# A change to a kernel

A Trainium2 kernel in raw Bass. Each change is traced through the code before it is run; then its result is given, and at the end why.

## The inputs

From the reference program:

~~~python
kernel_name = 'mk_rec_standalone_d1_rec_r8_2bf238'
_drawn_inputs = setup_inputs
def setup_inputs(seed: int=0):
    np.random.seed(seed)
    _w = jnp.asarray
    def _rec_inputs():
        import jax
        import jax.numpy as jnp
        _rk = jax.random.key(seed)
        r_behavior_emb = -0.000161372 + 0.999968 * jax.random.normal(jax.random.fold_in(_rk, 1), (512, 200, 128), jnp.float32)
        r_candidate_emb = 0.00222621 + 0.99962 * jax.random.normal(jax.random.fold_in(_rk, 2), (512, 128), jnp.float32)
        return (r_behavior_emb, r_candidate_emb)
    r_behavior_emb, r_candidate_emb = _rec_inputs()
    def _L0_rec_setup():
        import jax, jax.numpy as jnp
        import numpy as np
        B, S, E = (512, 200, 128)
        ATT_H, MLP_H = (128, 256)
        def _glorot(key, shape):
            fan_in, fan_out = (shape[0], shape[1])
            lim = np.sqrt(6.0 / (fan_in + fan_out)).astype(np.float32)
            return jax.random.uniform(key, shape, jnp.float32, -lim, lim)
        key = jax.random.key(seed)
        ks = jax.random.split(key, 10)
        return {'behavior_emb': jax.random.normal(ks[0], (B, S, E), jnp.float32), 'candidate_emb': jax.random.normal(ks[1], (B, E), jnp.float32), 'fc1_w': _glorot(ks[2], (2 * E, ATT_H)), 'fc1_b': jnp.zeros((ATT_H,), jnp.float32), 'fc2_w': _glorot(ks[3], (ATT_H, 1)), 'fc2_b': jnp.zeros((1,), jnp.float32), 'mlp1_w': _glorot(ks[4], (2 * E, MLP_H)), 'mlp1_b': jnp.zeros((MLP_H,), jnp.float32), 'mlp2_w': _glorot(ks[5], (MLP_H, 1)), 'mlp2_b': jnp.zeros((1,), jnp.float32)}
    _L0_rec_all = _L0_rec_setup()
    _L0_rec_in = {k: v for k, v in _L0_rec_all.items() if k in ('fc1_w', 'fc1_b', 'fc2_w', 'fc2_b', 'mlp1_w', 'mlp1_b', 'mlp2_w', 'mlp2_b')}
    del _L0_rec_all
    return {'r_behavior_emb': r_behavior_emb, 'r_candidate_emb': r_candidate_emb, 'L0_rec_fc1_w': _L0_rec_in['fc1_w'], 'L0_rec_fc1_b': _L0_rec_in['fc1_b'], 'L0_rec_fc2_w': _L0_rec_in['fc2_w'], 'L0_rec_fc2_b': _L0_rec_in['fc2_b'], 'L0_rec_mlp1_w': _L0_rec_in['mlp1_w'], 'L0_rec_mlp1_b': _L0_rec_in['mlp1_b'], 'L0_rec_mlp2_w': _L0_rec_in['mlp2_w'], 'L0_rec_mlp2_b': _L0_rec_in['mlp2_b']}
def setup_inputs(seed=0):
    import zlib
    import numpy as np
    out = dict(_drawn_inputs(seed))
    spreads = {'L0_rec_fc1_b': (0.0, 0.8), 'L0_rec_mlp1_b': (0.0, 0.1)}
    factors = {}
    for name, (base, spread) in spreads.items():
        noise = np.random.default_rng([zlib.crc32(name.encode()), seed]).standard_normal(out[name].shape)
        drawn = base * np.exp(spread * noise) if base else spread * noise
        out[name] = jnp.asarray(drawn.astype(out[name].dtype))
    for name, factor in factors.items():
        out[name] = (out[name] * factor).astype(out[name].dtype)
    return out
~~~

## The kernel

This version passes the check below. Parts that the changes do not touch are left out, as marked.

~~~python
from contextlib import ExitStack
import concourse.bass as bass
from concourse import mybir
F32 = mybir.dt.float32
F32R = mybir.dt.float32r
ALU = mybir.AluOpType
ACT = mybir.ActivationFunctionType
AX = mybir.AxisListType
P = 128
PARTS = 8
ROWS = P // PARTS
Q = 32
GROUPS = P // Q
HALF = GROUPS // 2
EACH = Q // PARTS
TILES = 25
WIDTH = TILES * Q
BANK = 512
RUN = 5
RUNS = TILES // RUN
WHOLE_TILES = TILES - TILES % GROUPS
X_BUFS = 4
XT_BUFS = 4
Z_BUFS = 3
Z_SHORT = (3, 11)
PHASE_AT = 1
WHOLE = 2
WARM_UP = 6
SHORT_WARM_UP = 25
TAIL = 4
WEIGHT_COLS = {"w_b": P, "b1": 1, "f2": 1, "b2": 1}
FIRST_COLS = {"w_c": P, "cand_t": 4 * P}
MASK_COLS = {"row_mask": 3 * ROWS, "fold": Q, "row_first": ROWS, "own_row": EACH, "same_row": P}
LATER_COLS = {"w_mlp": 4 * P, "b_mlp": 2, "w_out": 2, "b_out": 1}
def rotation(n, short):
    count = X_BUFS * GROUPS
    slots = list(range(n))
    for g in range(n, 2 * count):
        by_age = sorted(range(n), key=lambda b: max(i for i, used in enumerate(slots) if used == b))
        slots.append(by_age[1 if g % count in short else 0])
    assert slots[:count] == slots[count:]
    used = [next(d for d in range(1, count) if slots[count + g - d] == slots[g]) for g in range(count)]
    return slots[:count], used
Z_SLOTS, Z_BACK = rotation(Z_BUFS, Z_SHORT)
def attention_pooling_kernel(nc, behavior, behavior_t, cand_rest, weights_1, first, masks, later, out):
    B, S, E = behavior.shape
    H = P
    assert E == P and S == PARTS * TILES
    CHUNKS = B // ROWS
    NB = B // P
    assert NB == 4
    assert CHUNKS % X_BUFS == 0 and X_BUFS == XT_BUFS == GROUPS == 4
    PART_CHUNKS = [(0, CHUNKS - TAIL), (CHUNKS - TAIL, CHUNKS)]
    CAND_PARTS = [(0, 1), (1, NB)]
    behavior_v = behavior.rearrange("(c r) (a t) e -> c (r a) (t e)", r=ROWS, a=PARTS)
    with ExitStack() as ctx:
        def sb(name, shape, dt=F32):
            return ctx.enter_context(nc.sbuf_tensor(name, shape, dt))
        def sem(name):
            return ctx.enter_context(nc.semaphore(name))
        x = [sb(f"x{i}", [P, TILES * E]) for i in range(X_BUFS)]
        xt = [sb(f"xt{i}", [P, GROUPS, WIDTH]) for i in range(XT_BUFS)]
# ... lines 63 to 74 left out
        weight_sums = sb("weight_sums", [P, CHUNKS])
        pooled4 = sb("pooled4", [P, P])
        pooled_t = sb("pooled_t", [P, 2 * ROWS + B])
        weights_1_sb = sb("weights_1_sb", [P, sum(WEIGHT_COLS.values())])
        first_sb = sb("first_sb", [P, sum(FIRST_COLS.values())])
        masks_sb = sb("masks_sb", [P, sum(MASK_COLS.values())])
        later_sb = sb("later_sb", [P, sum(LATER_COLS.values())])
        def part_of(tile, cols, name):
            names = list(cols)
            at = sum(cols[n] for n in names[:names.index(name)])
            return tile[:, at:at + cols[name]]
        w_b, b1, f2, b2 = (part_of(weights_1_sb, WEIGHT_COLS, n) for n in WEIGHT_COLS)
        w_c, cand_t = (part_of(first_sb, FIRST_COLS, n) for n in FIRST_COLS)
        row_mask, fold, row_first, own_row, same_row = (part_of(masks_sb, MASK_COLS, n) for n in MASK_COLS)
        w_mlp, b_mlp, w_out, b_out = (part_of(later_sb, LATER_COLS, n) for n in LATER_COLS)
        w_mlp = w_mlp.rearrange("p (n h) -> p n h", n=2)
        pair_half = [slice(0, ROWS), slice(ROWS, 2 * ROWS)]
        row_mask = row_mask[:, ROWS:2 * ROWS]
        w_hi = sb("w_hi", [P, H], F32R)
        w_lo = sb("w_lo", [P, H], F32R)
        zeros = sb("zeros", [P, Q])
        f2_col = sb("f2_col", [P, Q])
        ones = sb("ones", [P, P])
        neg_bias = sb("neg_bias", [P, B])
        bias = sb("bias", [P, B])
        neg_f2 = sb("neg_f2", [P, 1])
        bias_f2 = sb("bias_f2", [P, B])
        shift_sel = sb("shift_sel", [P, CHUNKS, EACH])
        shift = sb("shift", [P, CHUNKS])
        inv_sums = sb("inv_sums", [P, CHUNKS])
        inv_sel = xt[0][:, 0, 0:B].rearrange("p (c r) -> p c r", r=ROWS)
        pooled_n = xt[1][:, 0, 0:B]
        z_all = xt[2][:, 0:2, 0:B]
        logit = sb("logit", [P, 2, B // GROUPS])
        quarter = [(b - a) * ROWS // GROUPS for a, b in PART_CHUNKS]
        z_ps = [ctx.enter_context(nc.psum_tensor(f"z_ps{i}", [P, 2 * BANK], F32)) for i in range(Z_BUFS)]
        s_ps = ctx.enter_context(nc.psum_tensor("s_ps", [P, BANK], F32))
        u_ps = ctx.enter_context(nc.psum_tensor("u_ps", [P, BANK], F32))
        end_z = [z_ps[Z_SLOTS[(X_BUFS - 1) * GROUPS + g]] for g in (1, 2, 3)]
        assert len({Z_SLOTS[(X_BUFS - 1) * GROUPS + g] for g in (1, 2, 3)}) == 3
        end_banks = [[z[:, 0:BANK], z[:, BANK:2 * BANK]] for z in end_z]
        last_pair_ps = end_banks[0][0]
        inverse_ps = [end_banks[0][1], end_banks[2][0]]
        mlp_ps = [end_banks[1], [s_ps[:, :], u_ps[:, :]]]
        logit_ps = [end_banks[2][1], inverse_ps[0]]
        xt_piece = [sem(f"xt_piece{i}") for i in range(GROUPS - 1)]
        xt_loaded = [sem(f"xt_loaded{i}") for i in range(XT_BUFS)]
        x_loaded = [sem(f"x_loaded{i}") for i in range(X_BUFS)]
        xt_half = sem("xt_half")
        x_half = sem("x_half")
        weights_1_loaded = sem("weights_1_loaded")
# ... lines 126 to 145 left out
        relu_made = sem("relu_made")
        scores_done = sem("scores_done")
        softmax_step = sem("softmax_step")
        weights_made = sem("weights_made")
        rows_cleared = sem("rows_cleared")
        masked = sem("masked")
        last_masked = sem("last_masked")
        warm = sem("warm")
        pooled_done = sem("pooled_done")
        pooled4_copied = sem("pooled4_copied")
        pooled_t_done = sem("pooled_t_done")
        pooled_t_copied = sem("pooled_t_copied")
        mlp_step = [sem(f"mlp_step{i}") for i in range(2)]
        row_sums_done = sem("row_sums_done")
        inv_done = sem("inv_done")
        z_all_done = sem("z_all_done")
        z_all_relu = [sem(f"z_all_relu{i}") for i in range(2)]
        logit_done = sem("logit_done")
        logit_made = sem("logit_made")
        stored = sem("stored")
        PAIR_STEPS = 7
        FIRST = 4
        LAST = CHUNKS - 1
        LAST_RUN = 13
        def periods(body, turns):
            def run(eng):
                for c in range(FIRST):
                    body(c, c % X_BUFS, c)
                with eng.Fori(0, turns) as turn:
                    for j in range(FIRST, FIRST + X_BUFS):
                        body(turn * X_BUFS + j, j % X_BUFS, FIRST)
                for c in range(FIRST + turns * X_BUFS, CHUNKS):
                    body(c, c % X_BUFS, LAST if c == LAST else FIRST)
            return run
        def loads(c, q):
            return (c + (X_BUFS - q)) * (16 // X_BUFS)
        def pair_steps(c):
            return c * PAIR_STEPS
        def z_view(q, g):
            return z_ps[Z_SLOTS[q * GROUPS + g]]
        def beside_z(q, g):
            return z_view(q, g)[:, WIDTH:WIDTH + 2 * ROWS]
        def score_runs(buf):
            return scores[:, buf, :].rearrange("p (t r) -> p r t", r=Q)[:, 0:RUNS, :]
        def pair_runs():
            return scores[:, :, :].rearrange("p c (t r) -> p c r t", r=Q)[:, :, 0:RUNS, :]
        def xh_of(q, g):
            return xh[g if g < 2 or q % 2 == 0 else g + 2]
        def hidden_of(q, g):
            if q % 2 == 0 and g < 2:
                return hidden_first[q // 2][g]
            return hidden_rest[g - 2 if q % 2 == 0 else g + 2]
        def hidden_free(c, q, g):
            return c - 3 if q % 2 == 0 and g < 2 else c - 1
# ... lines 200 to 211 left out
            def load_transposed(c, buf):
                if buf is None:
                    buf = c
                elif isinstance(c, int) and c < XT_BUFS + WHOLE:
                    sp.wait_ge(z_done, (c - XT_BUFS + 1) * GROUPS)
                else:
                    sp.wait_ge(xl_made, (c - XT_BUFS + 1 - WHOLE) * GROUPS)
                sp.dma_start(xt[buf][:, :, :], behavior_t[c, :, :, :]).then_inc(xt_loaded[buf], 16)
            def load(c, buf):
                if buf is None:
                    buf = c
                else:
                    sp.wait_ge(pooled_done, c + (1 - X_BUFS))
                sp.dma_start(x[buf][:, :], behavior_v[c, :, :]).then_inc(x_loaded[buf], 16)
# ... lines 226 to 255 left out
        def _(pool):
            nc.gpsimd.memset(ones[:, :], 1.0).then_inc(ones_made, 1)
            for buf in range(2):
                nc.gpsimd.memset(weights_by_row[buf][:, :, :], 0.0).then_inc(rows_cleared, 1)
            nc.gpsimd.memset(pooled4[:, :], 0.0).then_inc(pooled4_copied, 2)
            pool.wait_ge(rows_cleared, 2)
            pool.wait_ge(masks_loaded, 16)
            def mask_weights(c, buf, early, last):
                pool.wait_ge(weights_made, c + 1)
                if not last:
                    pool.wait_ge(xl_made, (c - buf + 3 - WHOLE) * GROUPS + (2 + buf))
                if not early:
                    pool.wait_ge(pooled_done, c - 1)
                nc.gpsimd.tensor_tensor(
                    weights_by_row[buf][:, :, pair_half[buf]],
                    weights[buf][:, :].unsqueeze(2).to_broadcast([P, TILES, ROWS]),
                    row_mask.unsqueeze(1).to_broadcast([P, TILES, ROWS]), ALU.mult).then_inc(masked, 1)
            for c in range(2):
                mask_weights(c, c, True, False)
# ... lines 275 to 279 left out
        def _(act):
            act.dma_start(weights_1_sb[:, :], weights_1).then_inc(weights_1_loaded, 16)
            act.dma_start(first_sb[:, 0:2 * P], first).then_inc(first_loaded, 16)
            act.wait_ge(setup_step, 1)
            nc.scalar.copy(part_max[:, :], zeros[:, :]).then_inc(part_max_cleared, 1)
            act.wait_ge(weights_1_loaded, 16)
            nc.scalar.copy(w_hi[:, :], w_b).then_inc(w_hi_made, 1)
            nc.scalar.mul(neg_f2[:, :], f2, -1.0).then_inc(neg_f2_made, 1)
            def high_half(c, q, g, loaded, early):
                if loaded is not None:
                    act.wait_ge(loaded[0], loaded[1])
                if not early:
                    act.wait_ge(z_done, c * GROUPS + (g + 1 - (GROUPS if g < 2 else 2 * GROUPS)))
                nc.scalar.copy(xh_of(q, g)[:, :], xt[q][:, g, :]).then_inc(xh_made, 1)
            def exponents(c, buf, steps, early):
                act.wait_ge(softmax_step, steps)
                if not early:
                    act.wait_ge(masked, c - 1)
                nc.scalar.activation(weights[buf][:, :].rearrange("p (r t) -> p r t", t=RUN), score_runs(buf), ACT.Exp,
                                     bias=exp_bias[buf][:, :],
                                     accum_out=weight_sums[:, bass.ds(c, 1)]).then_inc(weights_made, 1)
            def copy_pooled4(c, bank):
                act.wait_ge(pooled_done, c + 1)
                nc.scalar.copy(pooled4[:, :], bank[:, 0:P]).then_inc(pooled4_copied, 2)
            def copy_pooled_t(c, summed):
                act.wait_ge(pooled_t_done, c + 3)
                nc.scalar.copy(pooled_t[:, bass.ds((c + 1) * ROWS, 2 * ROWS)], summed).then_inc(pooled_t_copied, 2)
            def bias_times_f2():
                act.wait_ge(setup_step, 3)
                act.wait_ge(neg_f2_made, 1)
                nc.scalar.mul(bias_f2[:, :], neg_bias[:, :], neg_f2[:, :]).then_inc(bias_f2_made, 1)
            def positive_bias(part):
                a, b = (n * P for n in CAND_PARTS[part])
                act.wait_ge(setup_step, part + 2)
                nc.scalar.mul(bias[:, a:b], neg_bias[:, a:b], -1.0).then_inc(bias_made, 1)
            def biased_relu(c, q, g, phase):
                act.wait_ge(z_done, c * GROUPS + (g + 1))
                if g == 1 and phase == FIRST and q % 2 == 0:
                    copy_pooled_t(c - X_BUFS - 1, beside_z(q, g))
                if g == 1 and phase in (0, 2):
                    act.wait_ge(bias_made, phase // 2 + 1)
                if phase >= (X_BUFS if q % 2 == 0 and g == 1 else 2) and (q % 2 == 0 or g == 1):
                    act.wait_ge(scores_done, hidden_free(c, q, g))
                z = z_view(q, g)[:, 0:WIDTH].rearrange("p (t r) -> p t r", r=Q)
                for b in range(EACH):
                    mine = slice(b * PARTS, (b + 1) * PARTS)
                    op = nc.scalar.activation(hidden_of(q, g)[:, :, mine], z[:, :, mine], ACT.Relu,
                                              bias=bias[:, bass.ds(c * ROWS + g * EACH + b, 1)])
                op.then_inc(relu_made, 1)
            def relu(m):
                a, b = PART_CHUNKS[0]
                act.wait_ge(z_all_done, m + 1)
                nc.scalar.activation(z_all[:, m, a * ROWS:b * ROWS], mlp_ps[0][m][:, 0:(b - a) * ROWS], ACT.Relu,
                                     bias=b_mlp[:, m:m + 1]).then_inc(z_all_relu[0], 1)
            def period(c, q, phase):
                nq = (q + 1) % X_BUFS
                def next_half(g):
                    arrived = (xt_loaded[nq], loads(c + 1, nq)) if g == 0 else None
                    high_half(c + 1, nq, g, arrived, phase < (WHOLE if g < 2 else 2 * WHOLE - 1))
                if phase == 0:
                    positive_bias(0)
                    biased_relu(c, q, 1, phase)
                    biased_relu(c, q, 3, phase)
                    bias_times_f2()
                    positive_bias(1)
                    return
                if phase == LAST:
                    biased_relu(c, q, 1, phase)
                    biased_relu(c, q, 3, phase)
                    return
                if phase == 1:
                    biased_relu(c, q, 1, phase)
                    next_half(0)
                    next_half(1)
                    biased_relu(c, q, 3, phase)
                    next_half(2)
                    return
                if q % 2 == 1:
                    next_half(0)
                    biased_relu(c, q, 1, phase)
                    next_half(1)
                    biased_relu(c, q, 3, phase)
                    next_half(2)
                    if phase == 3:
                        exponents(0, 0, pair_steps(0) + 2 * (PAIR_STEPS - 1), True)
                        exponents(1, 1, pair_steps(0) + 2 * PAIR_STEPS, True)
                    return
                high_half(c, q, 3, None, phase == WHOLE)
                biased_relu(c, q, 1, phase)
                for g in range(GROUPS):
                    next_half(g)
                if phase > 2:
                    for n in range(2):
                        exponents(c - 2 + n, n, pair_steps(c - 2) + 2 * (PAIR_STEPS - 1 + n), False)
                    copy_pooled4(c - X_BUFS + 1, u_ps)
                biased_relu(c, q, 3, phase)
            periods(period, (CHUNKS - FIRST) // X_BUFS - 1)(act)
            copy_pooled_t(LAST - 4, u_ps[:, P:P + 2 * ROWS])
            for n in range(2):
                exponents(LAST - 1 + n, n, pair_steps(LAST - 1) + 2 * (PAIR_STEPS - 1 + n), False)
            copy_pooled4(LAST - 2, u_ps)
            copy_pooled_t(LAST - 2, u_ps[:, P:P + 2 * ROWS])
            relu(0)
            relu(1)
# ... lines 384 to 386 left out
        def _(dve):
            nc.vector.memset(zeros[:, :], 0.0).then_inc(setup_step, 1)
            dve.wait_ge(weights_1_loaded, 16)
            dve.wait_ge(setup_step, 1)
            nc.vector.tensor_copy(f2_col[:, RUNS:Q], zeros[:, RUNS:Q]).then_inc(f2_col_made, 1)
            nc.vector.tensor_copy(f2_col[:, 0:RUNS], f2.to_broadcast([P, RUNS])).then_inc(f2_col_made, 1)
            dve.wait_ge(w_hi_made, 1)
            nc.vector.tensor_tensor(w_lo[:, :], w_b, w_hi[:, :].bitcast(F32), ALU.subtract).then_inc(w_lo_made, 1)
            def negative_bias(part):
                a, b = (n * P for n in CAND_PARTS[part])
                dve.wait_ge(bias_done, part + 1)
                nc.vector.tensor_scalar(neg_bias[:, a:b], u_ps[:, a:b], b1, -1.0,
                                        ALU.add, ALU.mult).then_inc(setup_step, 1)
            def shifts():
                dve.wait_ge(shift_done, 1)
                dve.wait_ge(masks_loaded, 16)
                nc.vector.tensor_tensor(shift_sel[:, :, :],
                                        u_ps[:, 0:P].rearrange("p (c r) -> p c r", r=EACH),
                                        own_row.unsqueeze(1).to_broadcast([P, CHUNKS, EACH]),
                                        ALU.mult).then_inc(shift_step, 1)
                dve.wait_ge(shift_step, 1)
                nc.vector.reduce_sum(shift[:, :], shift_sel[:, :, :], axis=AX.X).then_inc(shift_step, 1)
                dve.wait_ge(shift_step, 2)
                nc.vector.tensor_scalar(shift[:, :], shift[:, :], b2, None, ALU.add).then_inc(shift_step, 1)
            def low_half(c, q, g):
                dve.wait_ge(xh_made, c * GROUPS + (g + 1 - WHOLE * GROUPS))
                nc.vector.tensor_tensor(xl[g][:, :], xt[q][:, g, :], xh_of(q, g)[:, :].bitcast(F32),
                                        ALU.subtract).then_inc(xl_made, 1)
            def biased_max(c, q, g, phase):
                dve.wait_ge(z_done, c * GROUPS + (g + 1))
                if phase >= (X_BUFS if q % 2 == 0 and g == 0 else 2) and (q % 2 == 0 or g == 0):
                    dve.wait_ge(scores_done, hidden_free(c, q, g))
                z = z_view(q, g)[:, 0:WIDTH].rearrange("p (t b s) -> p t b s", b=EACH, s=PARTS)
                nb = neg_bias[:, bass.ds(c * ROWS + g * EACH, EACH)].unsqueeze(1).unsqueeze(3)
                nc.vector.tensor_tensor(
                    hidden_of(q, g)[:, :, :].rearrange("p t (b s) -> p t b s", s=PARTS), z,
                    nb.to_broadcast([P, TILES, EACH, PARTS]), ALU.max).then_inc(hidden_made, 1)
            def softmax(c, step, early):
                if step == 0:
                    dve.wait_ge(scores_done, c + 2)
                    if not early:
                        dve.wait_ge(weights_made, c)
                    op = nc.vector.transpose(scores[:, :, :].rearrange("p c t -> p (c t)"), s_ps[:, 0:2 * RUN * Q])
                else:
                    dve.wait_ge(softmax_step, pair_steps(c) + 2 * step)
                if step == 1:
                    if early:
                        dve.wait_ge(part_max_cleared, 1)
                    op = nc.vector.tensor_reduce(part_max[:, 0:2], pair_runs(), axis=AX.XY, op=ALU.max)
                if step == 2:
                    op = nc.vector.transpose(part_max_t[:, :], part_max[:, :])
                if step == 3:
                    op = nc.vector.tensor_reduce(row_max_t[:, :],
                                                 part_max_t[:, :].rearrange("p (b s) -> p b s", s=PARTS),
                                                 axis=AX.X, op=ALU.max)
                if step == 4:
                    op = nc.vector.transpose(row_max[:, :].rearrange("p (b s) -> p b s", s=PARTS),
                                             row_max_t[:, :].unsqueeze(2).to_broadcast([P, EACH, PARTS]))
                if step >= 5:
                    k = step - 5
                    own = shift[:, bass.ds(c + k, 1)]
                    op = nc.vector.scalar_tensor_tensor(exp_bias[k][:, :], row_max[:, k:k + 1],
                                                        own, own, ALU.add, ALU.subtract, reverse1=True)
                op.then_inc(softmax_step, 2)
            def inverses(part, step):
                a, b = PART_CHUNKS[part]
                row_sums = inverse_ps[part]
                if step == 1:
                    dve.wait_ge(row_sums_done, part + 1)
                    op = nc.vector.reciprocal(inv_sums[:, a:b], row_sums[:, 0:b - a])
                if step == 2:
                    dve.wait_ge(mlp_step[part], 1)
                    op = nc.vector.tensor_tensor(
                        inv_sel[:, a:b, :], inv_sums[:, a:b].unsqueeze(2).to_broadcast([P, b - a, ROWS]),
                        row_first.unsqueeze(1).to_broadcast([P, b - a, ROWS]), ALU.mult)
                op.then_inc(mlp_step[part], 1)
            def normalise(part):
                a, b = PART_CHUNKS[part]
                inv = inverse_ps[part]
                dve.wait_ge(inv_done, part + 1)
                dve.wait_ge(pooled_t_copied, b + 2)
                nc.vector.tensor_tensor(pooled_n[:, a * ROWS:b * ROWS], inv[:, 0:(b - a) * ROWS],
                                        pooled_t[:, (a + 2) * ROWS:(b + 2) * ROWS], ALU.mult).then_inc(mlp_step[part], 1)
            negative_bias(0)
            dve.wait_ge(setup_step, 2)
            def period(c, q, phase):
                nq = (q + 1) % X_BUFS
                def next_low(g):
                    low_half(c + 1, nq, g)
                if phase == 0:
                    biased_max(c, q, 0, phase)
                    biased_max(c, q, 2, phase)
                    negative_bias(1)
                    return
                if phase == 2:
                    dve.wait_ge(setup_step, 3)
                biased_max(c, q, 0, phase)
                if phase == LAST:
                    low_half(c, q, 3)
                    biased_max(c, q, 2, phase)
                    return
                if phase == 1:
                    biased_max(c, q, 2, phase)
                    next_low(0)
                    next_low(1)
                    return
                if q % 2 == 1:
                    low_half(c, q, 3)
                    next_low(0)
                    biased_max(c, q, 2, phase)
                    next_low(1)
                    if phase == 3:
                        dve.wait_ge(shift_step, 3)
                        for n in range(1, PAIR_STEPS):
                            softmax(0, n, True)
                    return
                low_half(c, q, 2)
                low_half(c, q, 3)
                if phase == 2:
                    shifts()
                else:
                    for n in range(PAIR_STEPS):
                        softmax(c - 2, n, False)
                next_low(0)
                next_low(1)
                if phase == 2:
                    softmax(0, 0, True)
                biased_max(c, q, 2, phase)
                next_low(2)
            periods(period, (CHUNKS - FIRST) // X_BUFS - 1)(dve)
            def mask_last():
                buf = LAST % 2
                dve.wait_ge(weights_made, LAST + 1)
                dve.wait_ge(pooled_done, LAST - 1)
                nc.vector.tensor_tensor(
                    weights_by_row[buf][:, :, pair_half[buf]],
                    weights[buf][:, :].unsqueeze(2).to_broadcast([P, TILES, ROWS]),
                    row_mask.unsqueeze(1).to_broadcast([P, TILES, ROWS]), ALU.mult).then_inc(last_masked, 1)
            def last_relu(m):
                a, b = PART_CHUNKS[1]
                dve.wait_ge(z_all_done, 2 + m + 1)
                nc.vector.tensor_scalar(z_all[:, m, a * ROWS:b * ROWS], mlp_ps[1][m][:, 0:(b - a) * ROWS],
                                        b_mlp[:, m:m + 1], 0.0, ALU.add, ALU.max).then_inc(z_all_relu[1], 1)
            inverses(0, 1)
            inverses(0, 2)
            for n in range(PAIR_STEPS):
                softmax(LAST - 1, n, False)
            mask_last()
            normalise(0)
            inverses(1, 1)
            inverses(1, 2)
            def add_out_bias(part):
                dve.wait_ge(logit_done, part + 1)
                nc.vector.tensor_scalar(logit[:, part, 0:quarter[part]], logit_ps[part][:, 0:quarter[part]], b_out, None,
                                        ALU.add).then_inc(logit_made, 1)
            add_out_bias(0)
            normalise(1)
            last_relu(0)
            last_relu(1)
            add_out_bias(1)
        @block.tensor
        def _(pe):
            def banks_read(c, g):
                pe.wait_ge(relu_made if g % 2 else hidden_made, c * HALF + (g // 2 + 1))
            def products(c, q, g, early):
                z = z_view(q, g)
# ... lines 553 to 564 left out
                    nc.tensor.matmul(z[:, a:b], w_hi[:, :], xh_of(q, g)[:, a:b], start=True, stop=False)
                    nc.tensor.matmul(z[:, a:b], w_lo[:, :], xh_of(q, g)[:, a:b], start=False, stop=False)
                pe.wait_ge(xl_made, c * GROUPS + (g + 1 - WHOLE * GROUPS))
                for a, b in halves:
                    op = nc.tensor.matmul(z[:, a:b], w_hi[:, :], xl[g][:, a:b], start=False, stop=True)
                op.then_inc(z_done, 1)
            def score(c, q, taken):
                pe.wait_ge(hidden_made, c * HALF + HALF)
                pe.wait_ge(relu_made, c * HALF + HALF)
                if taken is not None:
                    pe.wait_ge(softmax_step, taken)
                for r in reversed(range(RUNS)):
                    rows = Q if r == RUNS - 1 else r + 1
                    for g in range(GROUPS):
                        op = nc.tensor.matmul(
                            s_ps[g * Q:g * Q + rows, q % 2 * RUN * Q:(q % 2 + 1) * RUN * Q]
                            .rearrange("p (t s) -> p t s", s=Q),
                            f2_col[:, 0:rows], hidden_of(q, g)[:, r * RUN:(r + 1) * RUN, :],
                            start=True, stop=True, tile_position=(0, g * Q))
                op.then_inc(scores_done, 1)
            def sum_tiles(c, q, bank, a, b, odd_after):
                buf = q % 2
                def tile(g, t, cols):
                    return nc.tensor.matmul(
                        bank[g * Q:(g + 1) * Q, cols], weights_by_row[buf][:, t, :],
                        x[q][:, t * E + cols.start:t * E + cols.stop], start=buf == 0 and t < GROUPS,
                        stop=buf == 1 and WHOLE_TILES - GROUPS <= t < WHOLE_TILES, tile_position=(0, g * Q))
                for t in range(a, b):
                    op = tile(t % GROUPS, t, slice(0, E))
                    if t == odd_after:
                        for last in range(WHOLE_TILES, TILES):
                            for g in range(GROUPS):
                                tile(g, last, slice(g * Q, (g + 1) * Q))
                return op
            def weighted_sum(c, q):
                pe.wait_ge(x_loaded[q], loads(c, q))
                pe.wait_ge(masked, c + 1)
                if q % 2 == 0:
                    pe.wait_ge(pooled4_copied, c + 2)
                sum_tiles(c, q, u_ps, 0, WHOLE_TILES, GROUPS - 1).then_inc(pooled_done, 1)
            def weighted_sum_alone(c):
                q = c % X_BUFS
                if q % 2 == 0:
                    pe.wait_ge(x_loaded[q], loads(c, q))
                    pe.wait_ge(relu_made, LAST * HALF + 1)
                    pe.wait_ge(masked, c + 1)
                    sum_tiles(c, q, last_pair_ps, 0, WHOLE_TILES, GROUPS - 1).then_inc(pooled_done, 1)
                else:
                    pe.wait_ge(x_half, 16)
                    pe.wait_ge(last_masked, 1)
                    sum_tiles(c, q, last_pair_ps, 0, LAST_RUN, None)
                    pe.wait_ge(x_loaded[q], loads(c, q))
                    sum_tiles(c, q, last_pair_ps, LAST_RUN, WHOLE_TILES, LAST_RUN).then_inc(pooled_done, 1)
            def transpose_sums(c, summed):
                pe.wait_ge(pooled4_copied, c + 3)
                nc.tensor.matmul(summed, pooled4[:, :], fold, start=True,
                                 stop=True).then_inc(pooled_t_done, 2)
            def shift_sums():
                pe.wait_ge(bias_f2_made, 1)
                for g in range(GROUPS):
                    op = nc.tensor.matmul(
                        u_ps[g * Q:(g + 1) * Q, 0:P].rearrange("p (c r) -> p c r", r=EACH), ones[:, 0:Q],
                        bias_f2[:, :].rearrange("p (c r) -> p c r", r=ROWS)[:, :, g * EACH:(g + 1) * EACH],
                        start=True, stop=True, tile_position=(0, g * Q))
                op.then_inc(shift_done, 1)
            def row_sums(part):
                a, b = PART_CHUNKS[part]
                pe.wait_ge(weights_made, b)
                pe.wait_ge(relu_made, LAST * HALF + part + 1)
                nc.tensor.matmul(inverse_ps[part][:, 0:b - a], same_row, weight_sums[:, a:b],
                                 start=True, stop=True).then_inc(row_sums_done, 1)
            def spread_inverses(part):
                a, b = PART_CHUNKS[part]
                pe.wait_ge(mlp_step[part], 2)
                nc.tensor.matmul(inverse_ps[part][:, 0:(b - a) * ROWS], ones[:, :],
                                 inv_sel[:, a:b, :].rearrange("p c r -> p (c r)"),
                                 start=True, stop=True).then_inc(inv_done, 1)
            def mlp_candidates(part, m):
                a, b = (n * ROWS for n in PART_CHUNKS[part])
                if part == 0 and m == 0:
                    pe.wait_ge(hidden_made, CHUNKS * HALF)
                if part == 1 and m == 0:
                    pe.wait_ge(softmax_step, pair_steps(LAST - 1) + 2)
                if part == 1 and m == 1:
                    pe.wait_ge(pooled_t_copied, LAST + 1)
                nc.tensor.matmul(mlp_ps[part][m][:, 0:b - a], w_mlp[:, 1, m * P:(m + 1) * P], cand_t[:, a:b],
                                 start=True, stop=False)
            def mlp_pooled(part, m):
                a, b = (n * ROWS for n in PART_CHUNKS[part])
                pe.wait_ge(mlp_step[part], 3)
                nc.tensor.matmul(mlp_ps[part][m][:, 0:b - a], w_mlp[:, 0, m * P:(m + 1) * P], pooled_n[:, a:b],
                                 start=False, stop=True).then_inc(z_all_done, 1)
            def logits(part):
                for m in range(2):
                    pe.wait_ge(z_all_relu[part], m + 1)
                    for g in range(GROUPS):
                        op = nc.tensor.matmul(logit_ps[part][g * Q:g * Q + 1, 0:quarter[part]], w_out[:, m:m + 1],
                                              z_all[:, m, bass.ds(PART_CHUNKS[part][0] * ROWS + g * quarter[part],
                                                                  quarter[part])],
                                              start=(m == 0), stop=(m == 1), tile_position=(0, g * Q))
                op.then_inc(logit_done, 1)
            def bias_products(part):
                a, b = (n * P for n in CAND_PARTS[part])
                pe.wait_ge([first_loaded, cand_rest_loaded][part], 16)
                if part > 0:
                    pe.wait_ge(setup_step, 2)
                nc.tensor.matmul(u_ps[:, a:b], w_c, cand_t[:, a:b], start=True, stop=True).then_inc(bias_done, 1)
            pe.wait_ge(ones_made, 1)
            for n in range(WARM_UP):
# ... lines 674 to 678 left out
            def period(c, q, phase):
                for g in range(GROUPS):
                    products(c, q, g, phase == 0 and g < Z_BUFS)
                    if phase == 0 and g == 0:
                        bias_products(0)
                    if phase == 0 and g == 3:
                        bias_products(1)
                    if phase == 1 and g == 3:
                        pe.wait_ge(w_lo_made, 1)
                        pe.wait_ge(masks_loaded, 16)
                    if phase == 3 and g == 3:
                        pe.wait_ge(shift_step, 1)
                    if g == PHASE_AT and phase >= 2 and q % 2 == 0:
                        if phase == 2:
                            shift_sums()
                            pe.wait_ge(f2_col_made, 2)
                        else:
                            transpose_sums(c - X_BUFS - 1, beside_z(q, g))
                        score(c - 2, (q - 2) % X_BUFS, None if phase == 2 else pair_steps(c - 4) + 2)
                        score(c - 1, (q - 1) % X_BUFS, None)
                        if phase > 2:
                            weighted_sum(c - 4, q)
                            weighted_sum(c - 3, (q + 1) % X_BUFS)
            periods(period, (CHUNKS - FIRST) // X_BUFS)(pe)
            pe.wait_ge(later_loaded, 16)
            row_sums(0)
            transpose_sums(LAST - 4, u_ps[:, P:P + 2 * ROWS])
            score(LAST - 1, (LAST - 1) % X_BUFS, pair_steps(LAST - 3) + 2)
            score(LAST, LAST % X_BUFS, None)
            pe.wait_ge(pooled_t_copied, LAST - 1)
            weighted_sum(LAST - 3, (LAST - 3) % X_BUFS)
            weighted_sum(LAST - 2, (LAST - 2) % X_BUFS)
            spread_inverses(0)
            for m in range(2):
                mlp_candidates(0, m)
            transpose_sums(LAST - 2, u_ps[:, P:P + 2 * ROWS])
            for m in range(2):
                mlp_candidates(1, m)
            row_sums(1)
            weighted_sum_alone(LAST - 1)
            mlp_pooled(0, 0)
            mlp_pooled(0, 1)
            spread_inverses(1)
            weighted_sum_alone(LAST)
            logits(0)
            transpose_sums(LAST, last_pair_ps[:, P:P + 2 * ROWS])
            mlp_pooled(1, 0)
            mlp_pooled(1, 1)
            logits(1)
def layout_constants():
    import numpy as np
    p = np.arange(P)[:, None]
    rows = np.arange(ROWS)[None, :]
    row_mask = p // PARTS == rows
    zeros = np.zeros_like(row_mask)
    each = [np.concatenate([zeros, row_mask, zeros], axis=1), p % Q == np.arange(Q)[None, :],
            row_mask & (p % PARTS == 0), (p // Q % 2 == 0) & (p % Q // PARTS == np.arange(EACH)[None, :]),
            p // PARTS == p.T // PARTS]
    return [m.astype(np.float32) for m in each]
def transposed_chunks(x):
    B, S, E = x.shape
    x = x.reshape(B // ROWS, GROUPS, EACH, PARTS, TILES, E)
    return x.transpose(0, 5, 1, 4, 2, 3).reshape(B // ROWS, E, GROUPS, WIDTH)
def kernel(r_behavior_emb, r_candidate_emb, L0_rec_fc1_w, L0_rec_fc1_b, L0_rec_fc2_w, L0_rec_fc2_b,
# ... lines 743 to 746 left out
    def column(v):
        v = np.asarray(v).reshape(-1)
        return np.broadcast_to(v, (P, 1)) if v.size == 1 else v.reshape(-1, P).T
# ... lines 750 to 762 left out
    args = [nc.dram_tensor(name, a.shape, mybir.dt.from_np(a.dtype), kind="ExternalInput").ap()
            for name, a in arrays.items()]
    args.append(nc.dram_tensor("out_logit", (r_behavior_emb.shape[0],), F32, kind="ExternalOutput").ap())
# ... lines 766 to 769 left out
~~~

## The check

Each version is built for the chip and then run in the instruction-level simulator with its race detector on. The run must end, and the outputs must be finite and agree with the reference within bounds. A version can fail by a data race, a semaphore race, a deadlock, NaN or inf, wrong values, a read of memory that it has not written, or a refusal by the build. The simulator fills memory that was never written with NaN and refuses most reads of bytes that still belong to an earlier tile.

## Change 1, to the kernel above

~~~diff
--- before.py
+++ after.py
@@ -30,7 +30,7 @@
 TAIL = 4
 WEIGHT_COLS = {"w_b": P, "b1": 1, "f2": 1, "b2": 1}
 FIRST_COLS = {"w_c": P, "cand_t": 4 * P}
-MASK_COLS = {"row_mask": 3 * ROWS, "fold": Q, "row_first": ROWS, "own_row": EACH, "same_row": P}
+MASK_COLS = {"row_mask": P + ROWS, "fold": Q, "own_row": EACH}
 LATER_COLS = {"w_mlp": 4 * P, "b_mlp": 2, "w_out": 2, "b_out": 1}
 def rotation(n, short):
     count = X_BUFS * GROUPS
@@ -85,10 +85,11 @@
             return tile[:, at:at + cols[name]]
         w_b, b1, f2, b2 = (part_of(weights_1_sb, WEIGHT_COLS, n) for n in WEIGHT_COLS)
         w_c, cand_t = (part_of(first_sb, FIRST_COLS, n) for n in FIRST_COLS)
-        row_mask, fold, row_first, own_row, same_row = (part_of(masks_sb, MASK_COLS, n) for n in MASK_COLS)
+        row_mask, fold, own_row = (part_of(masks_sb, MASK_COLS, n) for n in MASK_COLS)
         w_mlp, b_mlp, w_out, b_out = (part_of(later_sb, LATER_COLS, n) for n in LATER_COLS)
         w_mlp = w_mlp.rearrange("p (n h) -> p n h", n=2)
         pair_half = [slice(0, ROWS), slice(ROWS, 2 * ROWS)]
+        pair_rows = [row_mask[:, ROWS:], row_mask[:, 0:P]]
         row_mask = row_mask[:, ROWS:2 * ROWS]
         w_hi = sb("w_hi", [P, H], F32R)
         w_lo = sb("w_lo", [P, H], F32R)
@@ -101,9 +102,7 @@
         bias_f2 = sb("bias_f2", [P, B])
         shift_sel = sb("shift_sel", [P, CHUNKS, EACH])
         shift = sb("shift", [P, CHUNKS])
-        inv_sums = sb("inv_sums", [P, CHUNKS])
-        inv_sel = xt[0][:, 0, 0:B].rearrange("p (c r) -> p c r", r=ROWS)
-        pooled_n = xt[1][:, 0, 0:B]
+        inv_sums = sb("inv_sums", [P, 1])
         z_all = xt[2][:, 0:2, 0:B]
         logit = sb("logit", [P, 2, B // GROUPS])
         quarter = [(b - a) * ROWS // GROUPS for a, b in PART_CHUNKS]
@@ -114,9 +113,9 @@
         assert len({Z_SLOTS[(X_BUFS - 1) * GROUPS + g] for g in (1, 2, 3)}) == 3
         end_banks = [[z[:, 0:BANK], z[:, BANK:2 * BANK]] for z in end_z]
         last_pair_ps = end_banks[0][0]
-        inverse_ps = [end_banks[0][1], end_banks[2][0]]
         mlp_ps = [end_banks[1], [s_ps[:, :], u_ps[:, :]]]
-        logit_ps = [end_banks[2][1], inverse_ps[0]]
+        logit_ps = [end_banks[2][1], end_banks[0][1]]
+        row_sums_ps = s_ps[:, 2 * RUN * Q:2 * RUN * Q + 1]
         xt_piece = [sem(f"xt_piece{i}") for i in range(GROUPS - 1)]
         xt_loaded = [sem(f"xt_loaded{i}") for i in range(XT_BUFS)]
         x_loaded = [sem(f"x_loaded{i}") for i in range(X_BUFS)]
@@ -155,9 +154,8 @@
         pooled4_copied = sem("pooled4_copied")
         pooled_t_done = sem("pooled_t_done")
         pooled_t_copied = sem("pooled_t_copied")
-        mlp_step = [sem(f"mlp_step{i}") for i in range(2)]
         row_sums_done = sem("row_sums_done")
-        inv_done = sem("inv_done")
+        inv_made = sem("inv_made")
         z_all_done = sem("z_all_done")
         z_all_relu = [sem(f"z_all_relu{i}") for i in range(2)]
         logit_done = sem("logit_done")
@@ -299,8 +297,9 @@
                                      bias=exp_bias[buf][:, :],
                                      accum_out=weight_sums[:, bass.ds(c, 1)]).then_inc(weights_made, 1)
             def copy_pooled4(c, bank):
+                act.wait_ge(inv_made, c + 1)
                 act.wait_ge(pooled_done, c + 1)
-                nc.scalar.copy(pooled4[:, :], bank[:, 0:P]).then_inc(pooled4_copied, 2)
+                nc.scalar.mul(pooled4[:, :], bank[:, 0:P], inv_sums[:, :]).then_inc(pooled4_copied, 2)
             def copy_pooled_t(c, summed):
                 act.wait_ge(pooled_t_done, c + 3)
                 nc.scalar.copy(pooled_t[:, bass.ds((c + 1) * ROWS, 2 * ROWS)], summed).then_inc(pooled_t_copied, 2)
@@ -448,25 +447,10 @@
                     op = nc.vector.scalar_tensor_tensor(exp_bias[k][:, :], row_max[:, k:k + 1],
                                                         own, own, ALU.add, ALU.subtract, reverse1=True)
                 op.then_inc(softmax_step, 2)
-            def inverses(part, step):
-                a, b = PART_CHUNKS[part]
-                row_sums = inverse_ps[part]
-                if step == 1:
-                    dve.wait_ge(row_sums_done, part + 1)
-                    op = nc.vector.reciprocal(inv_sums[:, a:b], row_sums[:, 0:b - a])
-                if step == 2:
-                    dve.wait_ge(mlp_step[part], 1)
-                    op = nc.vector.tensor_tensor(
-                        inv_sel[:, a:b, :], inv_sums[:, a:b].unsqueeze(2).to_broadcast([P, b - a, ROWS]),
-                        row_first.unsqueeze(1).to_broadcast([P, b - a, ROWS]), ALU.mult)
-                op.then_inc(mlp_step[part], 1)
-            def normalise(part):
-                a, b = PART_CHUNKS[part]
-                inv = inverse_ps[part]
-                dve.wait_ge(inv_done, part + 1)
-                dve.wait_ge(pooled_t_copied, b + 2)
-                nc.vector.tensor_tensor(pooled_n[:, a * ROWS:b * ROWS], inv[:, 0:(b - a) * ROWS],
-                                        pooled_t[:, (a + 2) * ROWS:(b + 2) * ROWS], ALU.mult).then_inc(mlp_step[part], 1)
+            def inverses(c):
+                dve.wait_ge(row_sums_done, c + 2)
+                dve.wait_ge(pooled4_copied, c + 2)
+                nc.vector.reciprocal(inv_sums[:, :], row_sums_ps).then_inc(inv_made, 2)
             negative_bias(0)
             dve.wait_ge(setup_step, 2)
             def period(c, q, phase):
@@ -505,6 +489,7 @@
                 if phase == 2:
                     shifts()
                 else:
+                    inverses(c - X_BUFS)
                     for n in range(PAIR_STEPS):
                         softmax(c - 2, n, False)
                 next_low(0)
@@ -527,20 +512,16 @@
                 dve.wait_ge(z_all_done, 2 + m + 1)
                 nc.vector.tensor_scalar(z_all[:, m, a * ROWS:b * ROWS], mlp_ps[1][m][:, 0:(b - a) * ROWS],
                                         b_mlp[:, m:m + 1], 0.0, ALU.add, ALU.max).then_inc(z_all_relu[1], 1)
-            inverses(0, 1)
-            inverses(0, 2)
+            inverses(LAST - 3)
             for n in range(PAIR_STEPS):
                 softmax(LAST - 1, n, False)
             mask_last()
-            normalise(0)
-            inverses(1, 1)
-            inverses(1, 2)
+            inverses(LAST - 1)
             def add_out_bias(part):
                 dve.wait_ge(logit_done, part + 1)
                 nc.vector.tensor_scalar(logit[:, part, 0:quarter[part]], logit_ps[part][:, 0:quarter[part]], b_out, None,
                                         ALU.add).then_inc(logit_made, 1)
             add_out_bias(0)
-            normalise(1)
             last_relu(0)
             last_relu(1)
             add_out_bias(1)
@@ -568,11 +549,9 @@
                 for a, b in halves:
                     op = nc.tensor.matmul(z[:, a:b], w_hi[:, :], xl[g][:, a:b], start=False, stop=True)
                 op.then_inc(z_done, 1)
-            def score(c, q, taken):
+            def score(c, q):
                 pe.wait_ge(hidden_made, c * HALF + HALF)
                 pe.wait_ge(relu_made, c * HALF + HALF)
-                if taken is not None:
-                    pe.wait_ge(softmax_step, taken)
                 for r in reversed(range(RUNS)):
                     rows = Q if r == RUNS - 1 else r + 1
                     for g in range(GROUPS):
@@ -627,33 +606,28 @@
                         bias_f2[:, :].rearrange("p (c r) -> p c r", r=ROWS)[:, :, g * EACH:(g + 1) * EACH],
                         start=True, stop=True, tile_position=(0, g * Q))
                 op.then_inc(shift_done, 1)
-            def row_sums(part):
-                a, b = PART_CHUNKS[part]
-                pe.wait_ge(weights_made, b)
-                pe.wait_ge(relu_made, LAST * HALF + part + 1)
-                nc.tensor.matmul(inverse_ps[part][:, 0:b - a], same_row, weight_sums[:, a:b],
-                                 start=True, stop=True).then_inc(row_sums_done, 1)
-            def spread_inverses(part):
-                a, b = PART_CHUNKS[part]
-                pe.wait_ge(mlp_step[part], 2)
-                nc.tensor.matmul(inverse_ps[part][:, 0:(b - a) * ROWS], ones[:, :],
-                                 inv_sel[:, a:b, :].rearrange("p c r -> p (c r)"),
-                                 start=True, stop=True).then_inc(inv_done, 1)
+            def row_sums(c, taken):
+                pe.wait_ge(weights_made, c + 2)
+                pe.wait_ge(softmax_step, taken)
+                for n in range(2):
+                    op = nc.tensor.matmul(row_sums_ps, pair_rows[n], weight_sums[:, bass.ds(c + n, 1)], start=n == 0,
+                                          stop=n == 1)
+                op.then_inc(row_sums_done, 2)
             def mlp_candidates(part, m):
                 a, b = (n * ROWS for n in PART_CHUNKS[part])
                 if part == 0 and m == 0:
                     pe.wait_ge(hidden_made, CHUNKS * HALF)
                 if part == 1 and m == 0:
-                    pe.wait_ge(softmax_step, pair_steps(LAST - 1) + 2)
+                    pe.wait_ge(inv_made, CHUNKS)
                 if part == 1 and m == 1:
                     pe.wait_ge(pooled_t_copied, LAST + 1)
                 nc.tensor.matmul(mlp_ps[part][m][:, 0:b - a], w_mlp[:, 1, m * P:(m + 1) * P], cand_t[:, a:b],
                                  start=True, stop=False)
             def mlp_pooled(part, m):
                 a, b = (n * ROWS for n in PART_CHUNKS[part])
-                pe.wait_ge(mlp_step[part], 3)
-                nc.tensor.matmul(mlp_ps[part][m][:, 0:b - a], w_mlp[:, 0, m * P:(m + 1) * P], pooled_n[:, a:b],
-                                 start=False, stop=True).then_inc(z_all_done, 1)
+                pe.wait_ge(pooled_t_copied, PART_CHUNKS[part][1] + 2)
+                nc.tensor.matmul(mlp_ps[part][m][:, 0:b - a], w_mlp[:, 0, m * P:(m + 1) * P],
+                                 pooled_t[:, 2 * ROWS + a:2 * ROWS + b], start=False, stop=True).then_inc(z_all_done, 1)
             def logits(part):
                 for m in range(2):
                     pe.wait_ge(z_all_relu[part], m + 1)
@@ -694,36 +668,35 @@
                             pe.wait_ge(f2_col_made, 2)
                         else:
                             transpose_sums(c - X_BUFS - 1, beside_z(q, g))
-                        score(c - 2, (q - 2) % X_BUFS, None if phase == 2 else pair_steps(c - 4) + 2)
-                        score(c - 1, (q - 1) % X_BUFS, None)
+                            row_sums(c - X_BUFS, pair_steps(c - 4) + 2)
+                        score(c - 2, (q - 2) % X_BUFS)
+                        score(c - 1, (q - 1) % X_BUFS)
                         if phase > 2:
                             weighted_sum(c - 4, q)
                             weighted_sum(c - 3, (q + 1) % X_BUFS)
             periods(period, (CHUNKS - FIRST) // X_BUFS)(pe)
             pe.wait_ge(later_loaded, 16)
-            row_sums(0)
             transpose_sums(LAST - 4, u_ps[:, P:P + 2 * ROWS])
-            score(LAST - 1, (LAST - 1) % X_BUFS, pair_steps(LAST - 3) + 2)
-            score(LAST, LAST % X_BUFS, None)
+            row_sums(LAST - 3, pair_steps(LAST - 3) + 2)
+            score(LAST - 1, (LAST - 1) % X_BUFS)
+            score(LAST, LAST % X_BUFS)
             pe.wait_ge(pooled_t_copied, LAST - 1)
             weighted_sum(LAST - 3, (LAST - 3) % X_BUFS)
             weighted_sum(LAST - 2, (LAST - 2) % X_BUFS)
-            spread_inverses(0)
             for m in range(2):
                 mlp_candidates(0, m)
+            for m in range(2):
+                mlp_pooled(0, m)
             transpose_sums(LAST - 2, u_ps[:, P:P + 2 * ROWS])
+            row_sums(LAST - 1, pair_steps(LAST - 1) + 2)
+            weighted_sum_alone(LAST - 1)
             for m in range(2):
                 mlp_candidates(1, m)
-            row_sums(1)
-            weighted_sum_alone(LAST - 1)
-            mlp_pooled(0, 0)
-            mlp_pooled(0, 1)
-            spread_inverses(1)
+            logits(0)
             weighted_sum_alone(LAST)
-            logits(0)
             transpose_sums(LAST, last_pair_ps[:, P:P + 2 * ROWS])
-            mlp_pooled(1, 0)
-            mlp_pooled(1, 1)
+            for m in range(2):
+                mlp_pooled(1, m)
             logits(1)
 def layout_constants():
     import numpy as np
@@ -731,9 +704,8 @@
     rows = np.arange(ROWS)[None, :]
     row_mask = p // PARTS == rows
     zeros = np.zeros_like(row_mask)
-    each = [np.concatenate([zeros, row_mask, zeros], axis=1), p % Q == np.arange(Q)[None, :],
-            row_mask & (p % PARTS == 0), (p // Q % 2 == 0) & (p % Q // PARTS == np.arange(EACH)[None, :]),
-            p // PARTS == p.T // PARTS]
+    each = [np.concatenate(GROUPS * [zeros, row_mask] + [zeros], axis=1), p % Q == np.arange(Q)[None, :],
+            (p // Q % 2 == 0) & (p % Q // PARTS == np.arange(EACH)[None, :])]
     return [m.astype(np.float32) for m in each]
 def transposed_chunks(x):
     B, S, E = x.shape
~~~

### Trace

1. The diff, hunk by hunk.
- Masks: `row_mask` becomes 144 columns; `row_first` and `same_row` go; `pair_rows` is two 128-column windows.
- SBUF: `inv_sums` shrinks to `[P, 1]`; `inv_sel` and `pooled_n` go.
- PSUM: `inverse_ps` goes; `logit_ps[1]` keeps `end_banks[0][1]`; `row_sums_ps = s_ps[:, 320:321]` is new.
- Semaphores: `mlp_step` and `inv_done` go; `inv_made` is new.
- ACT: `copy_pooled4` waits on `inv_made` and multiplies by `inv_sums`.
- DVE: `inverses(c)` runs per pair, before `softmax(c - 2, ...)`, and twice in the tail; `normalise` goes.
- PE: `score` loses its `taken` wait; `row_sums(c, taken)` runs per pair before the two scores; `mlp_pooled` reads `pooled_t`; the tail is reordered.
- Host: the mask array is rebuilt.

2. Masks. Four `[zeros, row_mask]` plus one `zeros` give 4*32 + 16 = 144 = P + ROWS columns. `row_mask[:, 16:]` is mask, zeros repeated four times; `row_mask[:, 0:128]` is zeros, mask repeated four times. Is the old narrow `row_mask` still right? `row_mask[:, 16:32]` is the first mask block, and `pair_rows` is taken before that rebinding. This closes.

3. Arithmetic. Output partition m = 32g + 16n + r of `row_sums` gets the sum over p with p // 8 == r of `weight_sums[p, c+n]`. `sum_tiles` puts row r of chunk parity n at partition 32g + 16n + r, through `pair_half`. Each partition of `bank[:, 0:P]` is therefore multiplied by its own row's reciprocal, and `fold` then adds the four groups. The partial tile 24 lands on the same partitions, so it is scaled alike. Values agree with normalising later.

4. Accumulation in `s_ps`. The first matmul of `row_sums` has `start=True`, the second `start=False`. The Trainium skill says the first flag clears the bits of the whole bank on the written quadrants and not the data. No matmul comes between the two on PE, and each score matmul is a complete group, so nothing depends on cleared bits. The scores lying in columns 0:320 have been copied before `row_sums`, by `pe.wait_ge(softmax_step, taken)` with taken = pair_steps(c-4) + 2.

5. Counts, first trip c = 4. `row_sums(0, 2)` waits `weights_made >= 2`, supplied by the two `exponents` at phase 3, and `softmax_step >= 2`. It raises `row_sums_done` to 2. `inverses(0)` waits 2 there and `pooled4_copied >= 2`, which the memset supplies; it raises `inv_made` to 2. `copy_pooled4(1)` waits `inv_made >= 2` and `pooled_done >= 2`. All are met.
Middle trip c = 16: `row_sums(12, ...)` raises to 14; `inverses(12)` waits 14 and `pooled4_copied >= 14`, which is the initial 2 plus six copies; `copy_pooled4(13)` waits `inv_made >= 14`. All are met.
Tail: `row_sums(28)` gives 30 and `row_sums(30)` gives 32; `inverses(30)` waits `pooled4_copied >= 32`, reached by `copy_pooled4(29)`. That copy waits `inv_made >= 30`, from `inverses(28)`.

6. Could a cycle form, since PE now waits for `weights_made` before `score`? At c = 4 the exponents of pair 0 sit at the end of ACT's period 3, and their softmax at the end of DVE's period 3. Those need `z_done` of chunk 3, which PE has issued before. At c = 6 the exponents of pair 2 are in ACT's period 4, after relu(4, 1), and need `softmax(2)`, after `inverses(0)`; PE's row sums of pair 0 precede scores 2 and 3, with no wait back. For the tail, `mlp_pooled(0, m)` waits `pooled_t_copied >= 30`; calls start at c = -1 and leave c + 3, so `copy_pooled_t(27)` leaves 30. `mlp_candidates(1, 0)` waits `inv_made >= 32`, after `row_sums(30)` has been issued. No cycle appears. Lines 384 to 386, the last ACT copies, are left out.

7. `inv_sums` reuse. One column serves every pair. DVE overwrites it only after `dve.wait_ge(pooled4_copied, c + 2)`, which the previous ACT reader completes. Both directions are ordered, and the first reader follows `inv_made`. The scale operand is a `[P, 1]` fp32 SBUF tensor, as `neg_f2` already is. Closed.

8. `s_ps` between DVE and PE. DVE does `dve.wait_ge(row_sums_done, c + 2)`, then `nc.vector.reciprocal(inv_sums[:, :], row_sums_ps)`: a read of column 320 of the `s_ps` bank on all 128 partitions. PE, after `op.then_inc(row_sums_done, 2)`, goes directly to `score(c - 2, ...)`, which writes columns 0:160 or 160:320 of that bank on all four quadrants. Is the score held until the reciprocal ends?
At c = 4: `score(2)` waits `hidden_made >= 6` and `relu_made >= 6`; `score(3)` waits 8 and 8. DVE raises `hidden_made` to 8 in period 3, before it reaches `inverses(0)` in period 4. Neither wait implies `inv_made`. The removed `softmax_step` wait, now in `row_sums`, concerns only the old transpose. Nothing on PE waits for `inv_made` in the loop.

9. The bytes are disjoint, so is this a fault? The Trainium skill's PSUM page says that two different engines on one bank and quadrant at once collide, even at disjoint columns, and that guarding must be by bank and quadrant. The kernel's other lines observe that: `bias_products(1)` waits `setup_step >= 2` before writing `u_ps[:, 128:512]` while DVE's read covers only 0:128; and `pe.wait_ge(pooled_t_copied, LAST - 1)` holds `weighted_sum` in columns 0:128 while ACT reads 128:160.
The new pair has no such wait. Completion of `row_sums` releases DVE and leaves PE free to begin some 20 score matmuls per chunk in the same bank. The conflict recurs at each pair, and again between `row_sums(28)` and `score(30)`.

10. Other PSUM uses. `row_sums(30)` is followed by `mlp_candidates(1, 0)` into `s_ps`, held by `inv_made >= 32`. `logits(0)` writes z bank g = 3 after `score(LAST)` waited `relu_made >= 64`. `logit_ps[1]`, second bank of g = 1, is covered by the same wait. These close.

11. Forecast. Values, counts and progress hold. The one fault is that DVE's reciprocal reads a bank into which PE's next scores write with no order between them. It arises from c = 4, long before any output, so the expected failure is a PSUM bank conflict reported as a data race.

Verdict before the run: it fails with a data race (chance of passing: 12 in 100).

### Result

The version failed with a data race.

~~~text
PsumBankConflict: PSUM bank conflict (core 0): DVE READ(s_ps) and the earlier PE WRITE(s_ps) both use PSUM bank 6, partitions 0-31, and nothing orders them: the earlier instruction is PE instruction #169 and engine DVE is only synchronized with PE instructions through #156.
Prior Instruction I-1573 :  PE Matmult out=[dt.float32@s_ps_set:[[512, 2], [1, 160]]] in=[dt.float32@hidden_first1_0_set+160:[[800, 128], [1, 160]], dt.float32@f2_col_set:[[32, 128], [1, 2]]] start_tensor_calc=True stop_tensor_calc=True tile_size=(128, 32) tile_position=(0, 0) 
Current Instruction I-959 : DVE Reciprocal out=[dt.float32@inv_sums_set:[[1, 128], [1, 1]]] in=[dt.float32@s_ps_set+320:[[512, 128], [1, 1]]]  update:S[inv_made]+=2
~~~

## Trying a fix

Steps 8 and 9 found this: `I-1573`, PE #169, is `score(2)` for g = 0, r = 1, writing columns 0:160 of `s_ps`; `I-959` is the `Reciprocal` of column 320, ordered only after PE #156. The tail pair `row_sums(28)`, `score(30)` needs the same `inv_made` wait.

~~~diff
--- before.py
+++ after.py
@@ -670,4 +670,5 @@
                             transpose_sums(c - X_BUFS - 1, beside_z(q, g))
                             row_sums(c - X_BUFS, pair_steps(c - 4) + 2)
+                            pe.wait_ge(inv_made, c - 2)
                         score(c - 2, (q - 2) % X_BUFS)
                         score(c - 1, (q - 1) % X_BUFS)
@@ -679,4 +680,5 @@
             transpose_sums(LAST - 4, u_ps[:, P:P + 2 * ROWS])
             row_sums(LAST - 3, pair_steps(LAST - 3) + 2)
+            pe.wait_ge(inv_made, LAST - 1)
             score(LAST - 1, (LAST - 1) % X_BUFS)
             score(LAST, LAST % X_BUFS)
~~~

`inverses(c - 4)` leaves `inv_made` at c - 2, and `inverses(28)` leaves 30, so both waits hold the scores until the reciprocal has ended. The new risk is a cycle, but DVE reaches `inverses` needing only z products already issued and `pooled4_copied` from the previous pair. The later pair is already held by `inv_made >= 32`. The left-out ACT lines keep a hidden tail fault possible. Chance of passing: 84 in 100.

The patched version passed the check.

The run confirms that the two waits remove the conflict and that no deadlock follows, left-out ACT lines included; it was not run on a chip, and neither hunk was tested alone. The patch cures the fault and gives up the overlap of the scores with `reciprocal`. In the forecast, "needing only" is false: DVE also waits for `row_sums_done`, for `xh_made` in `low_half`, and for `scores_done` of earlier scores in `biased_max`. The wait could stand in `row_sums`, but would then hold `weighted_sum_alone(30)` too.

## Why change 1 failed

The deciding rule is the message's, and the Trainium skill's PSUM page agrees: guard by bank and quadrant, since disjoint columns still collide. In the passing kernel's loop the `s_ps` scores met only the softmax transpose there, held by score's `taken` wait. On a chip an overlap raises `PSUM_COLLISION` and can corrupt the read; not run.

The trace in hindsight. The forecast was right; steps 8 and 9 decided it. Step 6 puts all of pair 0's softmax at the end of DVE's period 3, but its first step, `softmax(0, 0, True)`, is in period 2; this changes nothing in the verdict. The result settles the doubt whether disjoint columns matter: the checker objects by bank and partitions. The failing run stopped at its first conflict, so it showed neither the recurrence at `score(30)` nor the closures in steps 6 and 10. The patched version ran to the end and passed with those tail lines, which bears the closures out; the recurrence was never seen to fail by itself, since both waits went in together.

To carry over. When a small result is placed in spare columns of a PSUM bank, list every other access to that bank in the quadrants used, whatever its engine and columns, and find the wait, explicit drain or barrier that orders each one against the result's writer and reader, wherever the two engines differ or the two are matmuls from different row tiles of one tiling mode. Here the missing one was the wait of the next score matmul for the result's reader.
